# A change to a kernel

A Trainium2 kernel in raw Bass. Each change is traced through the code before it is run; then its result is given, and at the end why.

## The inputs

From the reference program:

~~~python
kernel_name = 'mk_decoder_postln_d2_seqx_r4_151b4e'
~~~

The reference program's inputs, by name, type and shape:

~~~text
x: float32 [16, 128, 512]
ctx_2048: float32 [16, 128, 512]
L0_attn_wq_down: float32 [512, 192]
L0_attn_q_norm_w: float32 [192]
L0_attn_wq_up: float32 [192, 2048]
L0_attn_wq_rope: float32 [192, 1024]
L0_attn_wkv_down: float32 [512, 128]
L0_attn_kv_norm_w: float32 [128]
L0_attn_wkv_up: float32 [128, 4096]
L0_attn_wk_rope: float32 [512, 64]
L0_attn_wo: float32 [2048, 512]
L0_xattn_W_q: float32 [128, 512]
L0_xattn_W_kv: float32 [128, 1024]
L0_xattn_W_out: float32 [512, 128]
L0_xattn_b_out: float32 [128]
L0_ffn_in_gamma: float32 [512]
L0_ffn_in_beta: float32 [512]
L0_ffn_agg_w: float32 [512, 512]
L0_ffn_agg_b: float32 [512]
L0_ffn_pn_gamma: float32 [512]
L0_ffn_pn_beta: float32 [512]
L0_ffn_d1_w: float32 [512, 2048]
L0_ffn_d1_b: float32 [2048]
L0_ffn_d2_w: float32 [2048, 512]
L0_ffn_d2_b: float32 [512]
L0_ffn_bc_w: float32 [512, 512]
L0_ffn_bc_b: float32 [512]
L0_ffn_gate_w: float32 [512, 512]
L0_ffn_gate_b: float32 [512]
L0_ffn_out_gamma: float32 [512]
L0_ffn_out_beta: float32 [512]
L1_attn_Wq: float32 [512, 512]
L1_attn_bq: float32 [512]
L1_attn_Wk: float32 [512, 512]
L1_attn_bk: float32 [512]
L1_attn_Wv: float32 [512, 512]
L1_attn_bv: float32 [512]
L1_attn_Wo: float32 [512, 512]
L1_attn_bo: float32 [512]
L1_xattn_w: float32 [512]
L1_xattn_u: float32 [512]
L1_ffn_w1: float32 [2048, 512]
L1_ffn_w2: float32 [512, 2048]
~~~

## The kernel

This version passes the check below. Parts that the changes do not touch are left out, as marked.

~~~python
from contextlib import ExitStack
import concourse.bass as bass
from concourse import mybir
F32 = mybir.dt.float32
F32R = mybir.dt.float32r
BF16 = mybir.dt.bfloat16
ACT = mybir.ActivationFunctionType
ALU = mybir.AluOpType
X = mybir.AxisListType.X
B, T, D = 16, 128, 512
NC = D // 128
H0, QR, KVR, DN, DR = 16, 192, 128, 128, 64
# ... lines 13 to 17 left out
    def __init__(self, ctx, nc, name, uses, shared=None):
# ... lines 19 to 22 left out
        self.before = {}
# ... lines 24 to 27 left out
        self.after = {u: self.before[u] + parts for u, parts in uses}
# ... lines 29 to 35 left out
class Steps:
    def __init__(self, ctx, nc, name, steps):
        self.sem = ctx.enter_context(nc.semaphore(name))
        self.steps = steps.split()
        self.n = len(self.steps)
        self.given = 0
    def did(self, step):
        assert self.steps[self.given % self.n] == step, (step, self.steps[self.given % self.n])
        self.given += 1
        return self.sem, 1
    def at(self, b, step):
        return b * self.n + self.steps.index(step) + 1
# ... lines 48 to 50 left out
def wait_apart(eng, sem, value, tick):
    eng.wait_ge(sem, value)
    eng.sem_inc(tick, 1)
def reciprocal_deviation(pool, moments, at, steps, b, var, rstd, power, eps, tick, one="eps", two="rstd"):
    wait_apart(pool, moments, at, tick)
# ... lines 56 to 58 left out
def layer0_attention(nc, dram):
    with ExitStack() as ctx:
        def sb(name, shape, dt=F32):
            return ctx.enter_context(nc.sbuf_tensor(name, shape, dt))
        def sem(name):
            return ctx.enter_context(nc.semaphore(name))
# ... lines 65 to 182 left out
        at = Bank(ctx, nc, "at", [("x", 1), ("c", 4), ("p0", 1), ("p1", 1), ("p2", 1), ("p3", 1), ("k0", 1), ("k1", 1)])
# ... lines 184 to 195 left out
        rms_ready = Steps(ctx, nc, "rms_steps", "eps rstd")
# ... lines 197 to 202 left out
        n1_rstd = Steps(ctx, nc, "norm1_rstd_steps", "eps rstd")
# ... lines 204 to 215 left out
        n2_rstd = Steps(ctx, nc, "norm2_rstd_steps", "eps rstd")
# ... lines 217 to 231 left out
        def earlier(b, t, k):
            if t >= k:
                return b, t - k
            return None if isinstance(b, int) and b == 0 else (b - 1, t - k + TX)
# ... lines 236 to 261 left out
        def _(pe):
            def first(b):
                return isinstance(b, int) and b == 0
# ... lines 265 to 439 left out
        def _(act):
# ... lines 441 to 497 left out
            def output(b, h):
                if h == 4:
                    act.wait_ge(ay.filled, ay.full(b, "ya"))
                elif h == 0 and not (isinstance(b, int) and b == 0):
# ... lines 502 to 557 left out
        def _(dve):
            for bank in banks:
                dve.engine_nop().then_inc(bank.drained, START)
            def attn(b, s):
# ... lines 562 to 596 left out
                if s - 2 in SC:
                    g = SC.index(s - 2)
                    dve.wait_ge(a_exp, b * 4 + g + 1)
                    dve.reciprocal(ainv[:, g, :], asum[:, g, :]).then_inc(a_inv, 1)
# ... lines 601 to 620 left out
            def inverse(b, t):
                bank = xs[t % 2]
                dve.wait_ge(bank.drained, bank.read(b, f"s{t}"))
                dve.reciprocal(xinv[:, t % 4:t % 4 + 1], xsum[:, t % 4:t % 4 + 1]).then_inc(x_inv, 1)
# ... lines 625 to 753 left out
def thought(nc, dram, W, ident, identb, tick, tick2):
    with ExitStack() as ctx:
        def sb(name, shape, dt=F32):
            return ctx.enter_context(nc.sbuf_tensor(name, shape, dt))
# ... lines 758 to 782 left out
        with ExitStack() as c:
            act_s = Steps(c, nc, "first_scalar", "tT")
            dve_s = Steps(c, nc, "first_vector", "stats moments normed scaled t th")
            pool_s = Steps(c, nc, "first_gpsimd", "power ones eps rstd")
            pe_s = Steps(c, nc, "first_tensor", "t agg")
# ... lines 788 to 802 left out
            def _(pool):
                pool.memset(power[:], -0.5).then_inc(*pool_s.did("power"))
                pool.memset(ones[:], 1.0).then_inc(*pool_s.did("ones"))
                pool.wait_ge(dve_s.sem, dve_s.at(0, "moments"))
# ... lines 807 to 810 left out
            def _(dve):
                dve.wait_ge(weights_in, 80)
                dve.bn_stats(st[:, 0:6], th[:]).then_inc(*dve_s.did("stats"))
                dve.wait_ge(dve_s.sem, dve_s.at(0, "stats"))
                dve.bn_aggr(st[:, 6:8], st[:, 0:6]).then_inc(*dve_s.did("moments"))
# ... lines 816 to 839 left out
        with ExitStack() as c:
            act_s = Steps(c, nc, "steps_scalar", "g0 g1 w1b g2 w2b g3")
            dve_s = Steps(c, nc, "steps_vector", "stats moments normed scaled t biased "
                          "sum1 mean1 inv1 a10 a11 a12 a13 shift1 diag1 sum2 mean2 inv2 a2 shift2 diag2")
            pool_s = Steps(c, nc, "steps_gpsimd", "eps rstd")
# ... lines 845 to 865 left out
            def _(pool):
                with pool.Fori(0, K_STEPS) as k:
                    reciprocal_deviation(pool, dve_s.sem, dve_s.at(k, "moments"), pool_s, k, st[:, 7:8], rs[:],
                                         power[:], 1e-6, tick)
            @block.vector
            def _(dve):
# ... lines 872 to 881 left out
                with dve.Fori(0, K_STEPS) as k:
                    dve.wait_ge(dy.drained, k * 1 + START)
                    dve.bn_stats(st[:, 0:6], th[:]).then_inc(*dve_s.did("stats"))
                    wait_apart(dve, dve_s.sem, dve_s.at(k, "stats"), tick2)
                    dve.bn_aggr(st[:, 6:8], st[:, 0:6]).then_inc(*dve_s.did("moments"))
# ... lines 887 to 900 left out
                    dve.reciprocal(winv[:], wscale[:]).then_inc(*dve_s.did("inv1"))
                    dve.wait_ge(dve_s.sem, dve_s.at(k, "inv1"))
# ... lines 903 to 919 left out
                    dve.reciprocal(winv[:, 0:1], wscale[:, 0:1]).then_inc(*dve_s.did("inv2"))
                    dve.wait_ge(dve_s.sem, dve_s.at(k, "inv2"))
# ... lines 922 to 1025 left out
        with ExitStack() as c:
            steps = Steps(c, nc, "last_steps", "turned tT bc summed halved")
# ... lines 1028 to 1049 left out
            @block.vector
            def _(dve):
                dve.wait_ge(steps.sem, steps.at(0, "turned"))
                dve.tensor_copy(tT[:].rearrange("p c m -> p (c m)"), tp[:, 0:NC * B]).then_inc(*order["tT"])
                dve.wait_ge(steps.sem, steps.at(0, "bc"))
                dve.tensor_tensor(t[:], ps[0:B, :], small["bcb"][:], ALU.add).then_inc(*order["summed"])
                dve.wait_ge(steps.sem, steps.at(0, "summed"))
                dve.tensor_scalar(t[:], t[:], 0.5, None, ALU.mult).then_inc(*order["halved"])
H1, D1 = 16, 32
def second_layer(nc, dram, W, ident, identb, tick, tick2):
    with ExitStack() as ctx:
        def sb(name, shape, dt=F32):
            return ctx.enter_context(nc.sbuf_tensor(name, shape, dt))
        def sem(name):
            return ctx.enter_context(nc.semaphore(name))
        gate = sb("gate", [128, NC, D])
        wq, wk, wv, wo = (sb(n, [128, NC, D]) for n in ("wq1", "wk1", "wv1", "wo1"))
        rows = {n: sb(n, [128, D]) for n in ("gb", "og", "ob", "bo")}
        cols = {n: sb(n, [128, 4]) for n in ("bq", "bk", "bv", "wu", "ww")}
        causal = sb("causal2", [128, 128])
        power = sb("power2", [128, 1])
        wreset = sb("wreset", [128, NC, T])
        reset = sb("reset", [128, NC, T])
        x2 = sb("x2t", [128, D])
        hb = sb("hbt", [128, D])
        xT = sb("xTt", [128, NC, 128])
        tg = sb("tg", [128, D])
        r3 = sb("r3", [128, D])
        st = sb("st3", [128, 8])
        rs = sb("rs3", [128, 1])
        st4 = sb("st4", [128, 8])
        rs4 = sb("rs4", [128, 1])
        x3b = sb("x3b", [128, D])
        r4 = sb("r4", [128, D])
        x3T = sb("x3Tt", [128, NC, 128])
        qT = sb("qT1", [128, 4, 128])
        kT = sb("kT1", [128, 4, 128])
        v = sb("v1", [128, D])
        p = sb("p1", [128, 4, D])
        pT = sb("pT1", [128, 4, D])
        pmax = sb("pmax", [128, 4, 4])
        psum = sb("psum", [128, 4, 4])
        pinv = sb("pinv", [128, 4, 4])
        oT = sb("oT1", [128, 4, 128])
        x4 = sb("x4", [128, D])
        x4r = sb("x4r", [128, D])
        cx = sb("cx", [128, D])
        kk = sb("kk", [128, D])
        vv = sb("vv", [128, D])
        uk = sb("uk", [128, D])
        on = sb("on", [128, D + 1])
        pn = sb("pn", [128, D + 1])
        qn = sb("qn", [128, D + 1])
        ob_ = sb("obefore", [128, D])
        no = sb("no", [128, D])
        ae = sb("ae", [128, 2, D])
        a2 = sb("a2e2", [128, 2, D])
        r5 = sb("r5", [128, D])
        x5 = sb("x5", [128, D])
        st5 = sb("st5", [128, 8])
        rs5 = sb("rs5", [128, 1])
        sc = sb("sc", [128, 8])
        tq = sb("tq", [128, D])
        hmax = sb("hmax", [128, 4])
        xq = sb("xq", [128, D], BF16)
        xqT = sb("xqT", [128, NC, 128], BF16)
        h = sb("h1", [128, HID])
        hq = sb("hq", [128, HID], BF16)
        hqT = sb("hqT", [128, NH, 128], BF16)
        e = Bank(ctx, nc, "e", [("x2T", 1), ("gate", 1)])
        f = [Bank(ctx, nc, "f0", [("x3T", 1), ("s0", 1), ("p0", 1), ("o", 1), ("y", 1)]),
             Bank(ctx, nc, "f1", [("q", 1), ("s1", 1), ("p1", 1)]),
             Bank(ctx, nc, "f2", [("k", 1), ("s2", 1), ("p2", 1)]),
             Bank(ctx, nc, "f3", [("v", 1), ("s3", 1), ("p3", 1)])]
        kv = Bank(ctx, nc, "kv", [("kT", 1), ("vT", 1)])
        g = [Bank(ctx, nc, "g0", [("wkv", 1), ("h0", 1), ("h2", 1), ("t0", 1), ("t2", 1), ("y", 1)]),
             Bank(ctx, nc, "g1", [("xq", 1), ("h1", 1), ("h3", 1), ("t1", 1), ("t3", 1)])]
        weights_in = sem("second_weights_loaded")
        set_up = sem("recurrence_tables_made")
        x2_in, hb_in, cx_in, stored = sem("x2_loaded"), sem("half_broadcast_loaded"), sem("ctx2_loaded"), sem("out_stored")
# ... lines 1130 to 1136 stand in the diff
        A3 = Steps(ctx, nc, "stage3_scalar", "x4r expo expn")
        P3 = Steps(ctx, nc, "stage3_gpsimd", "uk before wo ev")
        D4 = Steps(ctx, nc, "stage4_vector", "stats moments x5 amax clip inv127 s127 m127 round bound "
                   "hm0 hm1 hm2 hm3 hmax hclip hinv hs127 hm127 hround0 hbound0 hround1 hbound1 scaled stats6 moments6 out")
        A4 = Steps(ctx, nc, "stage4_scalar", "xq g0 g1 g2 g3 hq0 hq1")
        P4 = Steps(ctx, nc, "stage4_gpsimd", "eps rstd eps6 rstd6")
        SLOTS = 9
        def pipeline(eng, stages):
            def iteration(i):
                for s in range(SLOTS):
                    for lead, stage in stages:
                        if not isinstance(i, int) or 0 <= i + lead < B:
                            stage(i + lead, s)
            for i in range(-4, 0):
                iteration(i)
            with eng.Fori(0, B - 4) as i:
                iteration(i)
            for i in range(B - 4, B):
                iteration(i)
        def first(b):
            return isinstance(b, int) and b == 0
        block = ctx.enter_context(nc.Block())
        def row(name, b):
            return dram[name][bass.ds(b, 1)].rearrange("o p n -> (o p) n") if not isinstance(b, int) else dram[name][b]
        @block.sync
        def _(sp):
            names = [(gate, "gate"), (wq, "wq1"), (wk, "wk1"), (wv, "wv1"), (wo, "wo1")]
            sp.dma_start(x2[:], dram["x2"][0]).then_inc(x2_in, 16)
            sp.dma_start(hb[:], dram["hb"][0:1, :].to_broadcast([128, D])).then_inc(hb_in, 16)
            sp.dma_start(cx[:], dram["ctx"][0]).then_inc(cx_in, 16)
            for tile, name in names:
                sp.dma_start(tile[:], dram[name]).then_inc(weights_in, 16)
            for n, tile in rows.items():
                sp.dma_start(tile[:], dram[n].to_broadcast([128, D])).then_inc(weights_in, 16)
# ... lines 1171 to 1177 stand in the diff
                    sp.wait_ge(hb_in, b * 16 + 16)
                    sp.dma_start(hb[:], dram["hb"][bass.ds(b + 1, 1), :].to_broadcast([128, D])).then_inc(hb_in, 16)
            def next_ctx(b, s):
                if s == 1 and not (isinstance(b, int) and b == B - 1):
                    sp.wait_ge(kv.filled, kv.full(b, "vT"))
                    sp.wait_ge(cx_in, b * 16 + 16)
                    sp.dma_start(cx[:], row("ctx", b + 1)).then_inc(cx_in, 16)
            def store(b, s):
                if s == 8:
                    sp.wait_ge(D4.sem, D4.at(b, "out"))
                    sp.dma_start(row("out", b), r5[:]).then_inc(stored, 16)
            pipeline(sp, ((0, store), (1, next_ctx), (3, next_x2)))
            sp.wait_ge(stored, B * 16 + START)
        @block.tensor
        def _(pe):
            def turn(bank, use, b, src, to=None):
                pe.wait_ge(bank.drained, bank.empty(b, use))
                half = src.dtype == BF16
                dst = bank.t[:].bitcast(BF16) if half else bank.t[:]
                for c in range(4):
                    mm = pe.transpose(dst[:, c * 128:(c + 1) * 128], src[:, c * 128:(c + 1) * 128],
                                      identb[:] if half else ident[:])
                mm.then_inc(bank.filled, 1)
            def stage1(b, s):
# ... lines 1202 to 1208 stand in the diff
                    mm.then_inc(e.filled, 1)
            def stage2a(b, s):
                if s == 4:
                    pe.wait_ge(D1_.sem, D1_.at(b, "x3"))
                    turn(f[0], "x3T", b, r3[:])
                if s == 5:
                    pe.wait_ge(f[0].drained, f[0].read(b, "x3T"))
                    for bank, use, w in ((f[1], "q", wq), (f[2], "k", wk)):
                        pe.wait_ge(bank.drained, bank.empty(b, use))
                        for m in range(4):
                            for c in range(NC):
# ... lines 1220 to 1230 stand in the diff
                        pe.wait_ge(f[j].drained, f[j].empty(b, f"s{j}"))
                        r = slice(j * D1, (j + 1) * D1)
                        for m in range(4):
# ... lines 1234 to 1244 stand in the diff
                        for m in range(4):
                            n = (4 * m + j) * D1
# ... lines 1247 to 1253 stand in the diff
                    mm.then_inc(f[0].filled, 1)
            def stage3(b, s):
                if s == 0:
                    pe.wait_ge(D2.sem, D2.at(b, "x4"))
                    turn(kv, "kT", b, x4[:])
                if s == 1:
                    pe.wait_ge(cx_in, b * 16 + 16)
                    turn(kv, "vT", b, cx[:])
            def stage4(b, s):
                if s == 0:
                    pe.wait_ge(D3.sem, D3.at(b, "y"))
                    turn(g[0], "wkv", b, no[:])
                if s == 2:
                    pe.wait_ge(A4.sem, A4.at(b, "xq"))
                    turn(g[1], "xq", b, xq[:])
                if s in (3, 4):
                    if s == 3:
                        pe.wait_ge(g[1].drained, g[1].read(b, "xq"))
                    for n in (2 * s - 6, 2 * s - 5):
                        bank = g[n % 2]
                        pe.wait_ge(bank.drained, bank.empty(b, f"h{n}"))
                        for c in range(NC):
                            mm = pe.matmul(bank.t[:], xqT[:, c, :], W["w1q"][:, c, n * D:(n + 1) * D],
                                           start=(c == 0), stop=(c == NC - 1))
                        mm.then_inc(bank.filled, 1)
                if s == 6:
                    for n in range(4):
                        pe.wait_ge(A4.sem, A4.at(b, f"hq{n // 2}"))
                        turn(g[n % 2], f"t{n}", b, hq[:, n * D:(n + 1) * D])
                if s == 7:
                    pe.wait_ge(g[1].drained, g[1].read(b, "t3"))
                    pe.wait_ge(g[0].drained, g[0].empty(b, "y"))
                    for c in range(NH):
                        mm = pe.matmul(g[0].t[:], hqT[:, c, :], W["w2q"][:, c, :], start=(c == 0), stop=(c == NH - 1))
                    mm.then_inc(g[0].filled, 1)
            pe.wait_ge(weights_in, 14 * 16)
            pipeline(pe, ((1, stage3), (2, stage2b), (3, stage2a), (4, stage1), (0, stage4)))
        @block.scalar
        def _(act):
            def drain(bank, use, b, out, **kw):
                act.wait_ge(bank.filled, bank.full(b, use))
                src = bank.t[:].bitcast(BF16)[:, 0:D] if out.dtype == BF16 else bank.t[:]
                act.activation(out, src, ACT.Copy, **kw).then_inc(bank.drained, 1)
            def flat(t):
                return t.rearrange("p c m -> p (c m)")
# ... lines 1299 to 1311 stand in the diff
                        act.wait_ge(D2.sem, D2.at(b, f"max{j}"))
                        for m in range(4):
                            tile = p[:, j, m * 128:(m + 1) * 128]
# ... lines 1315 to 1322 stand in the diff
                    drain(kv, "kT", b, kk[:])
                if s == 1:
                    if not first(b):
                        act.wait_ge(g[0].drained, g[0].read(b - 1, "wkv"))
                    act.activation(x4r[:], x4[:], ACT.Copy).then_inc(*A3.did("x4r"))
                if s == 2:
                    act.wait_ge(D3.sem, D3.at(b, "e"))
                    act.activation(ae[:], ae[:], ACT.Exp).then_inc(*A3.did("expo"))
                    act.wait_ge(D3.sem, D3.at(b, "e2"))
                    act.activation(a2[:], a2[:], ACT.Exp).then_inc(*A3.did("expn"))
            def stage4(b, s):
                if s == 2:
                    act.wait_ge(D4.sem, D4.at(b, "bound"))
                    act.activation(xq[:], tq[:], ACT.Copy, bias=-MAGIC).then_inc(*A4.did("xq"))
                    drain(g[1], "xq", b, flat(xqT[:]))
                if s == 4:
                    for n in range(4):
                        act.wait_ge(g[n % 2].drained, g[n % 2].read(b, f"h{n}"))
                        act.activation(h[:, n * D:(n + 1) * D], h[:, n * D:(n + 1) * D], ACT.Gelu_apprx_tanh)\
                            .then_inc(*A4.did(f"g{n}"))
                if s == 6:
                    for n in range(2):
                        act.wait_ge(D4.sem, D4.at(b, f"hbound{n}"))
                        act.activation(hq[:, n * HID // 2:(n + 1) * HID // 2], h[:, n * HID // 2:(n + 1) * HID // 2], ACT.Copy,
                                       bias=-MAGIC).then_inc(*A4.did(f"hq{n}"))
                    for n in (0, 2):
                        drain(g[0], f"t{n}", b, flat(hqT[:, 4 * n:4 * n + 4, :]))
            pipeline(act, ((0, stage4), (1, stage3), (2, stage2b), (3, stage2a), (4, stage1)))
        @block.gpsimd
        def _(pool):
            cst = Steps(ctx, nc, "constants_gpsimd", "power causal reset w z mask r resets")
            pool.memset(power[:], -0.5).then_inc(*cst.did("power"))
            pool.memset(causal[:], 0.0).then_inc(*cst.did("causal"))
            pool.memset(reset[:], 0.0).then_inc(*cst.did("reset"))
            pool.memset(on[:, 0:1], 0.0).then_inc(*cst.did("w"))
            pool.memset(pn[:, 0:1], 0.0)
            pool.memset(qn[:, 0:1], 0.0).then_inc(*cst.did("z"))
            pool.wait_ge(cst.sem, cst.at(0, "z"))
            pool.affine_select(out=causal[:], in_=causal[:], compare_op=ALU.is_ge, fill=MASKED, base=0,
                               pattern=[[-1, 128]], channel_multiplier=1).then_inc(*cst.did("mask"))
            pool.memset(reset[:, :, 0:1], NEVER).then_inc(*cst.did("r"))
            pool.wait_ge(weights_in, 14 * 16)
            pool.wait_ge(cst.sem, cst.at(0, "r"))
            pool.tensor_tensor(wreset[:], reset[:], cols["ww"][:].rearrange("p (c o) -> p c o", o=1)
                               .to_broadcast([128, NC, T]), ALU.add).then_inc(*cst.did("resets"))
# ... lines 1368 to 1383 stand in the diff
                if s == 4:
                    pool.wait_ge(D1_.sem, D1_.at(b, "x3"))
# ... lines 1386 to 1400 stand in the diff
                if s == 0:
                    pool.wait_ge(kv.drained, kv.read(b, "kT"))
                    pool.tensor_tensor(uk[:].rearrange("p (c t) -> p c t", c=NC), kk[:].rearrange("p (c t) -> p c t", c=NC),
                                       cols["wu"][:].rearrange("p (c o) -> p c o", o=1).to_broadcast([128, NC, T]),
                                       ALU.add).then_inc(*P3.did("uk"))
                if s == 1:
                    pool.wait_ge(D3.sem, D3.at(b, "on"))
                    pool.tensor_tensor(ob_[:], on[:, 0:D], reset[:].rearrange("p c t -> p (c t)"), ALU.add)\
                        .then_inc(*P3.did("before"))
                    pool.wait_ge(P3.sem, P3.at(b, "before"))
                    pool.tensor_tensor(a2[:, 0, :].rearrange("p (c t) -> p c t", c=NC),
                                       ob_[:].rearrange("p (c t) -> p c t", c=NC),
                                       cols["ww"][:].rearrange("p (c o) -> p c o", o=1).to_broadcast([128, NC, T]),
                                       ALU.add).then_inc(*P3.did("wo"))
                if s == 3:
                    pool.wait_ge(A3.sem, A3.at(b, "expo"))
                    pool.tensor_tensor(uk[:], ae[:, 1, :], vv[:], ALU.mult).then_inc(*P3.did("ev"))
            def stage4(b, s):
                if s == 0:
                    reciprocal_deviation(pool, D4.sem, D4.at(b, "moments"), P4, b, st5[:, 7:8], rs5[:], power[:], 1e-5,
                                         tick, "eps", "rstd")
                if s == 7:
                    reciprocal_deviation(pool, D4.sem, D4.at(b, "moments6"), P4, b, st5[:, 7:8], rs5[:], power[:], 1e-5,
                                         tick, "eps6", "rstd6")
            pipeline(pool, ((0, stage4), (1, stage3), (2, stage2b), (3, stage1b), (3, stage2a), (4, stage1)))
        @block.vector
        def _(dve):
            for bank in [e, *f, kv, *g]:
                dve.engine_nop().then_inc(bank.drained, START)
            dve.engine_nop().then_inc(stored, START)
            dve.wait_ge(weights_in, 14 * 16)
            dve.wait_ge(set_up, 1)
            def wide(ap):
                return ap.rearrange("p (c t) -> p c t", c=4)
            def each(ap):
                return ap.rearrange("p (c o) -> p c o", o=1).to_broadcast([128, 4, 128])
            def moments(steps, b, tile, stats, one, two):
                dve.bn_stats(stats[:, 0:6], tile).then_inc(*steps.did(one))
                wait_apart(dve, steps.sem, steps.at(b, one), tick2)
                dve.bn_aggr(stats[:, 6:8], stats[:, 0:6]).then_inc(*steps.did(two))
# ... lines 1441 to 1450 stand in the diff
                        dve.wait_ge(f[0].filled, f[0].full(b - 1, "x3T"))
                        dve.wait_ge(P2.sem, P2.at(b - 1, "x3b"))
                    dve.scalar_tensor_tensor(r3[:], tg[:], 1.0, hb[:], ALU.add, ALU.mult).then_inc(*D1_.did("gsum"))
                    after(D1_, b, "gsum")
# ... lines 1455 to 1471 stand in the diff
                if s == 5:
                    for bank, use, out, bias in ((f[1], "q", qT, "bq"), (f[2], "k", kT, "bk")):
                        dve.wait_ge(bank.filled, bank.full(b, use))
                        dve.tensor_tensor(out[:], wide(bank.t[:]), each(cols[bias][:]), ALU.add).then_inc(bank.drained, 1)
                if s == 6:
                    for j in range(4):
                        dve.wait_ge(f[j].filled, f[j].full(b, f"s{j}"))
                        dve.scalar_tensor_tensor(wide(p[:, j, :]), wide(f[j].t[:]), float(D1) ** -0.5, spread(causal[:], 4),
                                                 ALU.mult, ALU.add).then_inc(f[j].drained, 1)
# ... lines 1481 to 1501 stand in the diff
                        dve.wait_ge(A3.sem, A3.at(b - 1, "x4r"))
                    dve.tensor_scalar(x4[:], r4[:], st4[:, 6:7], rs4[:, 0:1], ALU.subtract, ALU.mult).then_inc(*D2.did("x4"))
            def stage3(b, s):
                if s == 0:
                    dve.wait_ge(kv.drained, kv.read(b, "kT"))
                    dve.tensor_tensor_scan(on[:, 1:D + 1], wreset[:].rearrange("p c t -> p (c t)"), kk[:], NEVER,
                                           ALU.add, ALU.max).then_inc(*D3.did("on"))
                if s == 1:
                    dve.wait_ge(kv.filled, kv.full(b, "vT"))
                    dve.tensor_copy(vv[:], kv.t[:]).then_inc(kv.drained, 1)
                if s == 2:
                    dve.wait_ge(P3.sem, P3.at(b, "before"))
                    if not first(b):
                        dve.wait_ge(g[0].filled, g[0].full(b - 1, "wkv"))
                    dve.tensor_tensor(no[:], ob_[:], uk[:], ALU.max).then_inc(*D3.did("no"))
                    after(D3, b, "no")
                    dve.tensor_tensor(ae[:, 0, :], ob_[:], no[:], ALU.subtract).then_inc(*D3.did("a"))
                    dve.tensor_tensor(ae[:, 1, :], uk[:], no[:], ALU.subtract).then_inc(*D3.did("e"))
                    dve.wait_ge(P3.sem, P3.at(b, "wo"))
                    dve.tensor_tensor(a2[:, 0, :], a2[:, 0, :], on[:, 1:D + 1], ALU.subtract).then_inc(*D3.did("a2"))
                    dve.tensor_tensor(a2[:, 1, :], kk[:], on[:, 1:D + 1], ALU.subtract).then_inc(*D3.did("e2"))
                if s == 3:
                    dve.wait_ge(A3.sem, A3.at(b, "expn"))
                    dve.tensor_tensor(kk[:], a2[:, 1, :], vv[:], ALU.mult).then_inc(*D3.did("e2v"))
                    after(D3, b, "e2v")
                    dve.tensor_tensor_scan(pn[:, 1:D + 1], a2[:, 0, :], kk[:], 0.0, ALU.mult, ALU.add)\
                        .then_inc(*D3.did("p"))
                    dve.tensor_tensor_scan(qn[:, 1:D + 1], a2[:, 0, :], a2[:, 1, :], 0.0, ALU.mult, ALU.add)\
                        .then_inc(*D3.did("q"))
                if s == 4:
                    after(D3, b, "q")
                    dve.tensor_tensor(no[:], ae[:, 0, :], pn[:, 0:D], ALU.mult).then_inc(*D3.did("ap"))
                    after(D3, b, "ap")
                    dve.wait_ge(P3.sem, P3.at(b, "ev"))
                    dve.tensor_tensor(no[:], no[:], uk[:], ALU.add).then_inc(*D3.did("num"))
                    dve.tensor_tensor(kk[:], ae[:, 0, :], qn[:, 0:D], ALU.mult).then_inc(*D3.did("aq"))
                    after(D3, b, "aq")
                    dve.tensor_tensor(kk[:], kk[:], ae[:, 1, :], ALU.add).then_inc(*D3.did("den"))
                if s == 5:
                    after(D3, b, "den")
                    dve.reciprocal(kk[:], kk[:]).then_inc(*D3.did("inv"))
                    after(D3, b, "inv")
                    dve.tensor_tensor(no[:], no[:], kk[:], ALU.mult).then_inc(*D3.did("y"))
            def stage4(b, s):
                def scales(n, steps):
                    top, clip, inv, s127, m127 = steps
                    k = slice(n, n + 1)
                    after(D4, b, top)
                    dve.tensor_scalar(sc[:, k], sc[:, k], 1e-5, None, ALU.max).then_inc(*D4.did(clip))
                    after(D4, b, clip)
                    dve.reciprocal(sc[:, n + 1:n + 2], sc[:, k]).then_inc(*D4.did(inv))
                    after(D4, b, inv)
                    dve.tensor_scalar(sc[:, n + 2:n + 3], sc[:, n + 1:n + 2], 127.0, None, ALU.mult).then_inc(*D4.did(s127))
                    dve.tensor_scalar(sc[:, n + 3:n + 4], sc[:, k], 1.0 / 127.0, None, ALU.mult).then_inc(*D4.did(m127))
                def quantise(tile, out, n, steps):
                    m127, rnd, bound = steps
                    after(D4, b, m127)
                    dve.tensor_scalar(out, tile, sc[:, n + 2:n + 3], MAGIC, ALU.mult, ALU.add).then_inc(*D4.did(rnd))
                    after(D4, b, rnd)
                    dve.tensor_scalar(out, out, MAGIC + 127.0, MAGIC - 128.0, ALU.min, ALU.max).then_inc(*D4.did(bound))
                def chunk_maximum(n):
                    dve.wait_ge(A4.sem, A4.at(b, f"g{n}"))
                    dve.tensor_reduce(hmax[:, n:n + 1], h[:, n * D:(n + 1) * D], X, ALU.max, apply_absolute_value=True)\
                        .then_inc(*D4.did(f"hm{n}"))
                if s == 0:
                    dve.wait_ge(g[0].filled, g[0].full(b, "wkv"))
                    dve.wait_ge(A3.sem, A3.at(b, "x4r"))
                    dve.tensor_tensor(x5[:], g[0].t[:], x4r[:], ALU.add).then_inc(g[0].drained, 1)
                    dve.wait_ge(g[0].drained, g[0].read(b, "wkv"))
                    moments(D4, b, x5[:], st5, "stats", "moments")
                if s == 1:
                    dve.wait_ge(P4.sem, P4.at(b, "rstd"))
                    dve.tensor_scalar(x5[:], x5[:], st5[:, 6:7], rs5[:, 0:1], ALU.subtract, ALU.mult).then_inc(*D4.did("x5"))
                    after(D4, b, "x5")
                    dve.tensor_reduce(sc[:, 0:1], x5[:], X, ALU.max, apply_absolute_value=True).then_inc(*D4.did("amax"))
                    scales(0, "amax clip inv127 s127 m127".split())
                    quantise(x5[:], tq[:], 0, "m127 round bound".split())
                if s in (3, 4):
                    for n in (2 * s - 6, 2 * s - 5):
                        bank = g[n % 2]
# ... lines 1582 to 1598 left out
                if s == 7:
# ... lines 1600 to 1606 left out
                    moments(D4, b, r5[:], st5, "stats6", "moments6")
# ... lines 1608 to 1610 left out
            pipeline(dve, ((0, stage4), (1, stage3), (2, stage2b), (3, stage1b), (3, stage2a), (4, stage1)))
def build(nc, dram):
    layer0_attention(nc, dram)
    with ExitStack() as ctx:
        def sb(name, shape, dt=F32):
            return ctx.enter_context(nc.sbuf_tensor(name, shape, dt))
# ... lines 1617 to 1620 left out
        tick = ctx.enter_context(nc.semaphore("gpsimd_waits2"))
# ... lines 1622 to 1633 left out
        thought(nc, dram, W, ident, identb, tick, tick2)
        second_layer(nc, dram, W, ident, identb, tick, tick2)
# ... lines 1636 to 1691 left out
~~~

## The check

Each version is built for the chip and then run in the instruction-level simulator with its race detector on. The run must end, and the outputs must be finite and agree with the reference within bounds. A version can fail by a data race, a semaphore race, a deadlock, NaN or inf, wrong values, a read of memory that it has not written, or a refusal by the build. The simulator fills memory that was never written with NaN and refuses most reads of bytes that still belong to an earlier tile. The race detector takes semaphore waits and drains, with what follows from them, as order. Queue order serves between TensorE's matmuls and transposes, except in the row-tile case below; on another engine it does not order a compute instruction's write after an earlier compute instruction's read, whatever the distance. It also counts as data races, when nothing orders them, two engines on one PSUM bank and 32-partition quadrant, reads included; two matmuls from different row tiles of one tiling mode into one bank and quadrant; and two Pool instructions in which different Q7 cores both read or both write the same 16 partitions, the cores being counted from each operand's start partition. A wait on an engine's compute instruction covers its earlier compute instructions. Most reads of SBUF or PSUM bytes last written under another tensor's name are refused, padding included.

## Change 1, to the kernel above

~~~diff
--- before.py
+++ after.py
@@ -1130,7 +1130,7 @@
         D1_ = Steps(ctx, nc, "stage1_vector", "gsum mixed stats moments normed x2sum stats3 moments3 x3")
         A1 = Steps(ctx, nc, "stage1_scalar", "tanh")
         P1 = Steps(ctx, nc, "stage1_gpsimd", "epsf rstdf og ob eps3 rstd3")
-        D2 = Steps(ctx, nc, "stage2_vector", "max0 max1 max2 max3 inv0 inv1 inv2 inv3 stats moments x4")
+        D2 = Steps(ctx, nc, "stage2_vector", "max0 max1 max2 max3 inv stats moments x4")
         A2 = Steps(ctx, nc, "stage2_scalar", "exp0 exp1 exp2 exp3")
         P2 = Steps(ctx, nc, "stage2_gpsimd", "x3b norm0 norm1 norm2 norm3 eps rstd")
         D3 = Steps(ctx, nc, "stage3_vector", "on no a e a2 e2 e2v p q ap num aq den inv y")
@@ -1171,7 +1171,7 @@
             for n, tile in cols.items():
                 sp.dma_start(tile[:], dram[n]).then_inc(weights_in, 16)
             def next_x2(b, s):
-                if s == 1 and not (isinstance(b, int) and b == B - 1):
+                if s == 2 and not (isinstance(b, int) and b == B - 1):
                     sp.wait_ge(D1_.sem, D1_.at(b, "x2sum"))
                     sp.wait_ge(x2_in, b * 16 + 16)
                     sp.dma_start(x2[:], row("x2", b + 1)).then_inc(x2_in, 16)
@@ -1202,7 +1202,7 @@
                 if s == 5:
                     pe.wait_ge(x2_in, b * 16 + 16)
                     turn(e, "x2T", b, x2[:])
-                if s == 6:
+                if s == 7:
                     pe.wait_ge(e.drained, e.read(b, "x2T"))
                     for c in range(NC):
                         mm = pe.matmul(e.t[:], xT[:, c, :], gate[:, c, :], start=(c == 0), stop=(c == NC - 1))
@@ -1220,11 +1220,11 @@
                                 mm = pe.matmul(bank.t[:, m * 128:(m + 1) * 128], w[:, c, m * 128:(m + 1) * 128],
                                                x3T[:, c, :], start=(c == 0), stop=(c == NC - 1))
                         mm.then_inc(bank.filled, 1)
+                if s == 6:
                     pe.wait_ge(f[3].drained, f[3].empty(b, "v"))
                     for c in range(NC):
                         mm = pe.matmul(f[3].t[:], x3T[:, c, :], wv[:, c, :], start=(c == 0), stop=(c == NC - 1))
                     mm.then_inc(f[3].filled, 1)
-                if s == 6:
                     pe.wait_ge(f[1].drained, f[1].read(b, "q"))
                     pe.wait_ge(f[2].drained, f[2].read(b, "k"))
                     for j in range(4):
@@ -1234,11 +1234,11 @@
                             mm = pe.matmul(f[j].t[:, m * 128:(m + 1) * 128], qT[r, m, :], kT[r, m, :], start=True, stop=True)
                         mm.then_inc(f[j].filled, 1)
             def stage2b(b, s):
-                if s in (0, 1):
-                    for j in (2 * s, 2 * s + 1):
+                if s in (1, 2):
+                    for j in (2 * s - 2, 2 * s - 1):
                         pe.wait_ge(P2.sem, P2.at(b, f"norm{j}"))
                         turn(f[j], f"p{j}", b, p[:, j, :])
-                if s == 1:
+                if s == 2:
                     pe.wait_ge(f[0].drained, f[0].empty(b, "o"))
                     for j in range(4):
                         pe.wait_ge(f[j].drained, f[j].read(b, f"p{j}"))
@@ -1247,7 +1247,7 @@
                             mm = pe.matmul(f[0].t[j * D1:(j + 1) * D1, m * 128:(m + 1) * 128], v[:, n:n + D1],
                                            pT[:, j, m * 128:(m + 1) * 128], start=True, stop=True)
                     mm.then_inc(f[0].filled, 1)
-                if s == 2:
+                if s == 3:
                     pe.wait_ge(f[0].drained, f[0].read(b, "o"))
                     for c in range(NC):
                         mm = pe.matmul(f[0].t[:], oT[:, c, :], wo[:, c, :], start=(c == 0), stop=(c == NC - 1))
@@ -1299,13 +1299,13 @@
             def stage1(b, s):
                 if s == 5:
                     drain(e, "x2T", b, flat(xT[:]))
-                if s == 6:
+                if s == 7:
                     act.wait_ge(e.drained, e.read(b, "gate"))
                     act.activation(tg[:], tg[:], ACT.Tanh, scale=0.5).then_inc(*A1.did("tanh"))
             def stage2a(b, s):
                 if s == 4:
                     drain(f[0], "x3T", b, flat(x3T[:]))
-                if s == 5:
+                if s == 6:
                     drain(f[3], "v", b, v[:])
                 if s == 7:
                     for j in range(4):
@@ -1315,8 +1315,8 @@
                             ex = act.activation(tile, tile, ACT.Exp, bias=pmax[:, j, m:m + 1], accum_out=psum[:, j, m:m + 1])
                         ex.then_inc(*A2.did(f"exp{j}"))
             def stage2b(b, s):
-                if s in (0, 1):
-                    for j in (2 * s, 2 * s + 1):
+                if s in (1, 2):
+                    for j in (2 * s - 2, 2 * s - 1):
                         drain(f[j], f"p{j}", b, pT[:, j, :])
             def stage3(b, s):
                 if s == 0:
@@ -1368,16 +1368,16 @@
             pool.wait_ge(cst.sem, cst.at(0, "resets"))
             pool.sem_inc(set_up, 1)
             def stage1(b, s):
-                if s == 7:
+                if s == 8:
                     reciprocal_deviation(pool, D1_.sem, D1_.at(b, "moments"), P1, b, st[:, 7:8], rs[:], power[:], 1e-6,
                                          tick, "epsf", "rstdf")
-                if s == 8:
+            def stage1b(b, s):
+                if s == 0:
                     pool.wait_ge(D1_.sem, D1_.at(b, "normed"))
                     pool.tensor_tensor(r3[:], r3[:], rows["og"][:], ALU.mult).then_inc(*P1.did("og"))
                     pool.wait_ge(P1.sem, P1.at(b, "og"))
                     pool.tensor_tensor(r3[:], r3[:], rows["ob"][:], ALU.add).then_inc(*P1.did("ob"))
-            def stage1b(b, s):
-                if s == 1:
+                if s == 2:
                     reciprocal_deviation(pool, D1_.sem, D1_.at(b, "moments3"), P1, b, st[:, 7:8], rs[:], power[:], 1e-5,
                                          tick, "eps3", "rstd3")
             def stage2a(b, s):
@@ -1386,15 +1386,15 @@
                     if not first(b):
                         pool.wait_ge(f[0].drained, f[0].read(b - 1, "y"))
                     pool.tensor_tensor(x3b[:], r3[:], rows["bo"][:], ALU.add).then_inc(*P2.did("x3b"))
-                if s == 7:
+                if s == 8:
+                    wait_apart(pool, D2.sem, D2.at(b, "inv"), tick)
                     for j in range(4):
-                        wait_apart(pool, D2.sem, D2.at(b, f"inv{j}"), tick)
                         for m in range(4):
                             tile = p[:, j, m * 128:(m + 1) * 128]
                             op = pool.tensor_scalar(tile, tile, pinv[:, j, m:m + 1], 1.0, ALU.mult, ALU.mult)
                         op.then_inc(*P2.did(f"norm{j}"))
             def stage2b(b, s):
-                if s == 2:
+                if s == 3:
                     reciprocal_deviation(pool, D2.sem, D2.at(b, "moments"), P2, b, st4[:, 7:8], rs4[:], power[:], 1e-5,
                                          tick)
             def stage3(b, s):
@@ -1441,10 +1441,10 @@
             def after(steps, b, step):
                 dve.wait_ge(steps.sem, steps.at(b, step))
             def stage1(b, s):
-                if s == 6:
+                if s == 7:
                     dve.wait_ge(e.filled, e.full(b, "gate"))
                     dve.tensor_tensor(tg[:], e.t[:], rows["gb"][:], ALU.add).then_inc(e.drained, 1)
-                if s == 7:
+                if s == 8:
                     dve.wait_ge(A1.sem, A1.at(b, "tanh"))
                     dve.wait_ge(hb_in, b * 16 + 16)
                     if not first(b):
@@ -1455,17 +1455,17 @@
                     dve.tensor_tensor(r3[:], r3[:], x2[:], ALU.add).then_inc(*D1_.did("mixed"))
                     after(D1_, b, "mixed")
                     moments(D1_, b, r3[:], st, "stats", "moments")
-                if s == 8:
+            def stage1b(b, s):
+                if s == 0:
                     dve.wait_ge(P1.sem, P1.at(b, "rstdf"))
                     dve.tensor_scalar(r3[:], r3[:], st[:, 6:7], rs[:, 0:1], ALU.subtract, ALU.mult)\
                         .then_inc(*D1_.did("normed"))
-            def stage1b(b, s):
-                if s == 1:
+                if s == 2:
                     dve.wait_ge(P1.sem, P1.at(b, "ob"))
                     dve.tensor_tensor(r3[:], r3[:], x2[:], ALU.add).then_inc(*D1_.did("x2sum"))
                     after(D1_, b, "x2sum")
                     moments(D1_, b, r3[:], st, "stats3", "moments3")
-                if s == 2:
+                if s == 3:
                     dve.wait_ge(P1.sem, P1.at(b, "rstd3"))
                     dve.tensor_scalar(r3[:], r3[:], st[:, 6:7], rs[:, 0:1], ALU.subtract, ALU.mult).then_inc(*D1_.did("x3"))
             def stage2a(b, s):
@@ -1481,21 +1481,20 @@
                         dve.wait_ge(f[j].drained, f[j].read(b, f"s{j}"))
                         dve.tensor_reduce(pmax[:, j, :], wide(p[:, j, :]), X, ALU.max, negate=True)\
                             .then_inc(*D2.did(f"max{j}"))
-                if s == 7:
-                    for j in range(4):
-                        dve.wait_ge(A2.sem, A2.at(b, f"exp{j}"))
-                        dve.reciprocal(pinv[:, j, :], psum[:, j, :]).then_inc(*D2.did(f"inv{j}"))
+                if s == 8:
+                    dve.wait_ge(A2.sem, A2.at(b, "exp3"))
+                    dve.reciprocal(pinv[:], psum[:]).then_inc(*D2.did("inv"))
             def stage2b(b, s):
-                if s == 1:
+                if s == 2:
                     dve.wait_ge(f[0].filled, f[0].full(b, "o"))
                     dve.tensor_tensor(oT[:], wide(f[0].t[:]), each(cols["bv"][:]), ALU.add).then_inc(f[0].drained, 1)
-                if s == 2:
+                if s == 3:
                     dve.wait_ge(f[0].filled, f[0].full(b, "y"))
                     dve.wait_ge(P2.sem, P2.at(b, "x3b"))
                     dve.tensor_tensor(r4[:], f[0].t[:], x3b[:], ALU.add).then_inc(f[0].drained, 1)
                     dve.wait_ge(f[0].drained, f[0].read(b, "y"))
                     moments(D2, b, r4[:], st4, "stats", "moments")
-                if s == 3:
+                if s == 4:
                     dve.wait_ge(P2.sem, P2.at(b, "rstd"))
                     if not first(b):
                         dve.wait_ge(kv.filled, kv.full(b - 1, "kT"))
~~~

### Trace

1. The diff, hunk by hunk.
 - D2 step list: inv0..inv3 become one `inv`, so 11 steps become 8.
 - sync `next_x2`: s 1 to 2 (x2, hb, x2_in, hb_in).
 - PE stage1: gate matmul s 6 to 7 (bank e).
 - PE stage2a: v matmul moves from s 5 to the head of s 6 (bank f[3]).
 - PE stage2b: p turns at s 1, 2; o at 2; y at 3 (f[0..3], pT, oT).
 - ACT stage1: tanh to s 7. ACT stage2a: v drain from s 5 to s 6. ACT stage2b: p drains to s 1, 2.
 - Pool: rstdf to s 8; og/ob into stage1b s 0; rstd3 to s 2; norms to s 8 with one wait on `inv`; stage2b to s 3.
 - DVE: gate add at s 7, gsum..moments at s 8, normed at stage1b s 0, x2sum at s 2, x3 at s 3; one reciprocal over pinv/psum [128,4,4] at s 8; stage2b at s 2, 3, 4.

2. Step counters. Do the `did` assertions still match issue order? On DVE an iteration i issues D2 as stats, moments (s 3), x4 (s 4) of b=i+2, then max0..3 (s 6) and inv (s 8) of b=i+3. That is the list order rotated, and `at(b, step)` is b*8+index+1. D1_ issues normed (s 0), x2sum, stats3, moments3 (s 2), x3 (s 3) for b=i+3, then gsum..moments (s 8) for i+4. P1 issues og, ob, eps3, rstd3, then epsf, rstdf. P2 issues eps, rstd (s 3), x3b (s 4), norm0..3 (s 8). All match.

3. Merged reciprocal. Does the wait on exp3 cover psum of j=0..2? ACT issues exp0..exp3 in one loop on one engine, and a wait on an instruction covers its earlier ones. pinv is then written for all 16 columns, and Pool waits `D2.at(b, "inv")` before its first read. For an earlier trip, Pool's reads of pinv precede norm3 of b-1, which PE awaits before its p3 turn, and the later s and exp steps follow from that. This closes.

4. x2. Does the DMA at s 2 overwrite x2 too soon? It waits for x2sum of b, the last DVE read, and x2sum follows the gate matmul and hence PE's x2T read of the same b. PE's next x2T turn waits `x2_in` at b*16+16. Closed by `sp.wait_ge(D1_.sem, D1_.at(b, "x2sum"))`.

5. r3, st, rs across stage1 and stage1b. The gsum of b=i+4 at s 8 waits for `f[0].full(b - 1, "x3T")` and for x3b of b-1, both issued at s 4. st is rewritten by stats only after gsum and mixed, which come after x3 of b-1 through those waits. Closed.

6. Bank f[3]: its uses are v, s3, p3, one drain part each. PE at s 6 now runs, in order, `pe.wait_ge(f[3].drained, f[3].empty(b, "v"))`, the v matmul with `mm.then_inc(f[3].filled, 1)`, the waits for q and k, then for j = 0..3 `pe.wait_ge(f[j].drained, f[j].empty(b, f"s{j}"))`. At j=3 that wait needs v of the same b to be drained: with three drain parts per b, for b=3 that is 9+1=10 drains beyond the initial count. The body of `empty` is left out, but its use ahead of every overwrite, and the listing of v before s3, give that meaning. The only drain of v is ACT's `drain(f[3], "v", b, v[:])`, now also at s 6.

7. Can ACT reach that drain while PE waits? ACT's pipeline is `((0, stage4), (1, stage3), (2, stage2b), (3, stage2a), (4, stage1))`, so within s 6 stage4 comes before stage2a. ACT stage4 at s 6 writes hq in two halves, then runs `for n in (0, 2): drain(g[0], f"t{n}", ...)`, which waits `act.wait_ge(bank.filled, bank.full(b, use))` for t0. That fill is PE's `turn(g[n % 2], f"t{n}", ...)` in stage4 at s 6.
 PE's pipeline is `((1, stage3), (2, stage2b), (3, stage2a), (4, stage1), (0, stage4))`: stage4 comes last. So within slot 6 PE issues v, s0..s3 of b=i+3 before t0 of b=i.

8. Running the trips.
 - i=-3, -2, -1: stage2a handles b=0, 1, 2 while stage4 has i+0 < 0 and is skipped. ACT goes straight to the v drain, PE's s3 wait is met, and the trips go on.
 - i=0, the first Fori trip: PE s 6 does v of b=3 and then stops at the f[3] wait before s3. ACT s 6 is in stage4 of b=0; once hbound0 and hbound1 come it waits for t0 in g[0]. t0 of b=0 is behind PE's stop; the v drain of b=3 is behind ACT's stop.
 - A middle trip would meet the same order; the last trips (i >= 13) have no stage2a.

9. Could something else release either side? f[3].drained is raised by DVE for s3 (which needs PE's s3 fill), by ACT for p3 and v, and once at the start. g[0].filled for t0 comes from PE only. PE's waits hold its queue: the Trainium skill's tensor engine page lets only LDWEIGHTS be pulled ahead of in-flight MATMULs, and the matmuls and transposes stay in program order. ACT is strict FIFO by the same page. Before the change, ACT's drain of v stood at s 5, ahead of the t drains, and PE's v matmul also stood at s 5, so no cycle existed.

10. Remaining places. The o chain: PE at s 2 waits p0..p3 drained by ACT at s 1, 2; ACT's stage4 s 2 comes first and waits for D4 `bound` and PE's xq turn. PE's xq turn sits in stage4 s 2, after stage2b s 2, whose o matmul waits for `f[j].read(b, "p3")`. ACT's p2 and p3 drains at s 2 stand after its stage4 `drain(g[1], "xq", ...)`. This is a second cycle of the same form, with p2/p3 against xq, and in trip i=0 it comes earlier: PE turns p2, p3 of b=2, waits for their drains, and xq of b=0 is behind it, while ACT waits for xq before those drains.

11. Step 8 is corrected by step 10: the stop in trip i=0 is already at slot 2, and the slot 6 cycle stands behind it. Both cycles come from fixed program orders and do not depend on timing. No data race or illegal operand was found on the way, and the prologue trips carry no stage4. The forecast is a hang in the first loop trip, with PE and ACT waiting on each other.

Verdict before the run: it deadlocks (chance of passing: 3 in 100).

### Result

The version deadlocked.

~~~text
DeadlockException: Deadlock detected!
simulate(): machine quiescent with 39 timeline(s) still parked — deadlock:
  core 0 I-6362: parked on SemWait { wait: SyncWait { sync_type: semaphore, id: 195, ant_name: Some("f2_drained"), wait_mode: sem_ge_reg, wait_value: None, wait_reg: Some("PE_tmp_6354") }, receive_overhead_ns: 29 }
  core 0 I-7251: parked on SemWait { wait: SyncWait { sync_type: semaphore, id: 202, ant_name: Some("g1_filled"), wait_mode: sem_ge_reg, wait_value: None, wait_reg: Some("Activation_tmp_7248") }, receive_overhead_ns: 8 }
  core 0 I-7698: parked on SemWait { wait: SyncWait { sync_type: semaphore, id: 210, ant_name: Some("stage1_vector"), wait_mode: sem_ge_reg, wait_value: None, wait_reg: Some("Pool_tmp_7695") }, receive_overhead_ns: 8 }
  core 0 I-8209: parked on SemWait { wait: SyncWait { sync_type: semaphore, id: 190, ant_name: Some("f0_filled"), wait_mode: sem_ge_reg, wait_value: None, wait_reg: Some("DVE_tmp_8206") }, receive_overhead_ns: 7 }
[cut]
~~~

## Trying a fix

Step 10 found this: I-6362 is PE's wait on f2_drained for p2, and I-7251 is ACT's wait on g1_filled for xq. The I-7698 and I-8209 waits follow; the rest is cut. ACT needs PE's stage order, which also closes step 7's v/t0 cycle.

~~~diff
--- before.py
+++ after.py
@@ -1348,5 +1348,5 @@
                     for n in (0, 2):
                         drain(g[0], f"t{n}", b, flat(hqT[:, 4 * n:4 * n + 4, :]))
-            pipeline(act, ((0, stage4), (1, stage3), (2, stage2b), (3, stage2a), (4, stage1)))
+            pipeline(act, ((1, stage3), (2, stage2b), (3, stage2a), (4, stage1), (0, stage4)))
         @block.gpsimd
         def _(pool):
~~~

ACT now drains p2 and p3 before xq in slot 2, and v before t0 in slot 6, as PE fills them; every moved slot survives. The order within A4, A3 and A2 is unchanged. In slot 4 the x3T drain now precedes the gelus, which is safe unless left-out DVE lines call `chunk_maximum` already in slot 3, ahead of x3. That is unlikely, so a pass is expected. Chance of passing: 90 in 100.

The patched version passed the check.

The run confirms the slot 2 cycle and that one ACT order serves both slots; the slot 6 mending was not tested alone, and the patched version was not run on a chip. The patch cures the fault and keeps every hunk. It puts ACT's stage4 last in every slot, in slot 4 too, which had no cycle. "ACT needs PE's stage order" is too strong: dropping the moves also removes the cycles. The forecast on `chunk_maximum` guessed at left-out lines.

## Why change 1 failed

The deciding rule is in-order issue: the Trainium skill's tensor engine page makes ACT strict FIFO and keeps matmuls in program order, so a fill behind a parked wait cannot come forward. Before the change the p2 and p3 drains stood at slot 1, where ACT's stage4 does nothing, so they were done before xq came up. A chip would hang too: the skill's hang page names an unsatisfiable set of waits among the usual causes of a hang.

The trace in hindsight. Step 10 decided it. Step 8 is false in "i=0, the first Fori trip: PE s 6 does v of b=3 and then stops at the f[3] wait before s3": PE stops in slot 2 of that trip, at the f[2] wait of the o matmul for b=2, and never reaches slot 6. ACT does not reach its slot 6 wait for t0 in that trip either: it stops in slot 2, at the drain of xq. Step 11 already put this right. The slot 6 cycle follows from the same printed lists but no run reached it; the patched version lacks it, since ACT there drains v before t0. Step 6 rested on the left-out body of `empty`. The patched version's run leaves no race showing in what steps 3 to 5 closed.

To carry over. When a change moves stages into other slots of a software pipeline, compare, within each slot and across slots, the order in which the engines run the stages that feed each other: a fill queued behind a wait on one engine, and the drain which that wait needs queued behind the fill's reader on another, make a hang.
